# A change to a kernel

A Trainium2 kernel in raw Bass for eight cores. Each change is traced through the code before it is run; then its result is given, and at the end why.

## The inputs

From the reference program:

~~~python
kernel_name = 'mk_prb_d1_jaxref_1024_2c8306'
def setup_inputs(seed: int = 0):
    np.random.seed(seed)
    _w = jnp.asarray
    def _L0_attn_setup():
        import jax, jax.numpy as jnp
        import numpy as np
        B, T, E = (2, 2048, 1024)
        H, DH = (16, 64)
        DKV = 256
        DR = 32
        def _rope(x):
            d = x.shape[-1]
            t = x.shape[-2]
            half = d // 2
            inv = 1.0 / 10000.0 ** (jnp.arange(half, dtype=jnp.float32) / half)
            ang = jnp.arange(t, dtype=jnp.float32)[:, None] * inv[None, :]
            cos, sin = (jnp.cos(ang), jnp.sin(ang))
            x1, x2 = (x[..., :half], x[..., half:])
            return jnp.concatenate([x1 * cos - x2 * sin, x2 * cos + x1 * sin], axis=-1)
        key = jax.random.key(seed)
        ks = jax.random.split(key, 9)
        s = 0.02
        return {'x': jax.random.normal(ks[0], (B, T, E), dtype=jnp.float32), 'Wq': jax.random.normal(ks[1], (E, H * DH), dtype=jnp.float32) * s, 'Wqr': jax.random.normal(ks[2], (E, H * DR), dtype=jnp.float32) * s, 'Wkr': jax.random.normal(ks[3], (E, DR), dtype=jnp.float32) * s, 'Wkvd': jax.random.normal(ks[4], (E, DKV), dtype=jnp.float32) * s, 'Wku': jax.random.normal(ks[5], (DKV, H * DH), dtype=jnp.float32) * s, 'Wvu': jax.random.normal(ks[6], (DKV, H * DH), dtype=jnp.float32) * s, 'Wo': jax.random.normal(ks[7], (E, E), dtype=jnp.float32) * s, 'lobo_log': jnp.zeros((H,), dtype=jnp.float32)}
    _L0_attn_in = _L0_attn_setup()
    def _L0_ffn_setup():
        import jax, jax.numpy as jnp
        import numpy as np
        MANT_BITS = 8
        _PWL_X = jnp.linspace(-4.0, 4.0, 33, dtype=jnp.float32)
        _PWL_Y = 0.5 * _PWL_X * (1.0 + jax.lax.erf(_PWL_X / jnp.sqrt(jnp.float32(2.0))))
        def float2fix(x, mantissa_bits):
            s = jnp.float32(2.0 ** mantissa_bits)
            q = jnp.round(x * s) / s
            return x + jax.lax.stop_gradient(q - x)
        def pwlin_gelu_basic(x, mantissa_bits_in, mantissa_bits_out):
            xq = float2fix(x, mantissa_bits_in)
            y = jnp.interp(xq, _PWL_X, _PWL_Y)
            y = jnp.where(xq > 4.0, xq, jnp.where(xq < -4.0, jnp.float32(0.0), y))
            return float2fix(y, mantissa_bits_out)
        key = jax.random.key(seed)
        k_x, k_w1, k_b1, k_w2, k_b2 = jax.random.split(key, 5)
        dim, ff_dim = (1024, 4096)
        B, S = (32, 512)
        sc1 = 1.0 / np.sqrt(dim)
        sc2 = 1.0 / np.sqrt(ff_dim)
        return {'x': jax.random.normal(k_x, (B, S, dim), dtype=jnp.float32), 'w1': jax.random.uniform(k_w1, (dim, ff_dim), jnp.float32, -sc1, sc1), 'b1': jax.random.uniform(k_b1, (ff_dim,), jnp.float32, -sc1, sc1), 'w2': jax.random.uniform(k_w2, (ff_dim, dim), jnp.float32, -sc2, sc2), 'b2': jax.random.uniform(k_b2, (dim,), jnp.float32, -sc2, sc2)}
    _L0_ffn_in = _L0_ffn_setup()
    _d = {
        "L0_attn_x": _L0_attn_in["x"],
        "L0_attn_Wq": _L0_attn_in["Wq"],
        "L0_attn_Wqr": _L0_attn_in["Wqr"],
        "L0_attn_Wkr": _L0_attn_in["Wkr"],
        "L0_attn_Wkvd": _L0_attn_in["Wkvd"],
        "L0_attn_Wku": _L0_attn_in["Wku"],
        "L0_attn_Wvu": _L0_attn_in["Wvu"],
        "L0_attn_Wo": _L0_attn_in["Wo"],
        "L0_attn_lobo_log": _L0_attn_in["lobo_log"],
        "L0_ffn_w1": _L0_ffn_in["w1"],
        "L0_ffn_b1": _L0_ffn_in["b1"],
        "L0_ffn_w2": _L0_ffn_in["w2"],
        "L0_ffn_b2": _L0_ffn_in["b2"],
    }
    _x0 = _d["L0_attn_x"]
    _d["L0_attn_x"] = jax.random.normal(jax.random.fold_in(jax.random.key(seed), 1), (4, 4096, 1024), dtype=_x0.dtype)
    del _x0
    return _d
~~~

## The kernel

This version passes the check below. Parts that the changes do not touch are left out, as marked.

~~~python
import numpy as np
import ml_dtypes
from contextlib import ExitStack
import concourse.bass as bass
import concourse.mybir as mybir
from concourse.bass_utils import run_bass_kernel_spmd
F32 = mybir.dt.float32
BF16 = mybir.dt.bfloat16
AF = mybir.ActivationFunctionType
ALU = mybir.AluOpType
AX = mybir.AxisListType
B, T, E = 4, 4096, 1024
H = 16
FF = 4096
SCALE96 = float(np.float32(1.0) / np.sqrt(np.float32(96.0), dtype=np.float32))
NEG_BIG = -1.0e20
LN_EPS = 1e-5
ROUND = 49152.0
SEG = 3145728.0
UNITS = 40
PERIODS = 16
def host_tables(half):
# ... lines 23 to 31 left out
    cq = np.ascontiguousarray(np.tile(cos[tok_q].T, (8, 1)))
    sq = np.ascontiguousarray(np.tile(sin[tok_q].T, (8, 1)))
# ... lines 34 to 94 left out
def unit(u):
    for qb in range(4):
        if u < 4 * qb + 4:
            return qb, u, 512 - 128 * max(0, u - 4 * qb)
        u -= 4 * qb + 4
def build_program(nc):
    def din(name, shape):
        return nc.dram_tensor(name, shape, F32, kind="ExternalInput").ap()
    xbd, xtd = din("xb", [T, E]), din("xt", [E, 2048])
# ... lines 104 to 110 left out
    outd = nc.dram_tensor("out", [E, 2048], F32, kind="ExternalOutput").ap()
    w1bf = nc.dram_tensor("w1bf", [FF, E], BF16, kind="Internal").ap()
    w2bf = nc.dram_tensor("w2bf", [FF, E], BF16, kind="Internal").ap()
    wobf = nc.dram_tensor("wobf", [E, E], BF16, kind="Internal").ap()
    rsd = nc.dram_tensor("rsd", [T, 512], F32, kind="Internal").ap()
    keep = ExitStack()
    def sem(name):
        return keep.enter_context(nc.semaphore(name))
    s_bar, s_cst, s_wat = sem("bar"), sem("cst"), sem("wat")
    s_xin = [sem(f"xin{i}") for i in range(4)]
    s_tr = [sem(f"tr{i}") for i in range(4)]
    s_tabq = [sem(f"tabq{i}") for i in range(2)]
    s_tabk = [sem(f"tabk{i}") for i in range(2)]
    s_ln, s_vh, s_pmm, s_pa, s_pd = sem("ln"), sem("vh"), sem("pmm"), sem("pa"), sem("pd")
    s_var, s_std, s_wqt, s_wkt = sem("var"), sem("std"), sem("wqt"), sem("wkt")
    s_ini, s_qh, s_mrow = sem("ini"), [sem("qh0"), sem("qh1")], sem("mrow")
    s_st, s_ex, s_pv, s_yf = sem("st"), sem("ex"), sem("pv"), sem("yf")
    s_rp, s_mx, s_kev, s_mxf, s_tm, s_m3 = (sem("rp"), sem("mx"), sem("kev"),
                                            sem("mxf"), sem("tm"), sem("m3"))
    s_ytr, s_wf, s_row, s_vr = sem("ytr"), sem("wf"), sem("row"), sem("vr")
    s_w1 = [sem(f"w1l{i}") for i in range(4)]
    s_w2 = [sem(f"w2l{i}") for i in range(4)]
    s_wo, s_xt, s_rl = sem("wol"), [sem("xt0"), sem("xt1")], [sem("rl0"), sem("rl1")]
    s_rs, s_os = [sem("rs0"), sem("rs1")], [sem("os0"), sem("os1")]
    s_hmm, s_f, s_g, s_hq = sem("hmm"), sem("fev"), sem("gel"), sem("hq")
    s_v1, s_v2, s_v3, s_v4, s_v5, s_v6 = (sem(f"v{i}") for i in range(1, 7))
    s_out, s_oev, s_oa = sem("outm"), sem("oev"), sem("oa")
    def sb(stack, name, shape, dt):
        return stack.enter_context(nc.sbuf_tensor(name, shape, dt))
    XNQ = sb(keep, "xnTq", [128, 8, 2048], BF16)
    QC = sb(keep, "qc", [128, 8, 2048], BF16)
    c_tile = sb(keep, "c_tile", [128, H], F32)
    b1t, b2t = sb(keep, "b1t", [128, 32], F32), sb(keep, "b2t", [128, 8], F32)
    gb = sb(keep, "biases", [128, 3], F32)
    idn = sb(keep, "idn_sb", [128, 128], F32)
    idb = sb(keep, "idn_bf", [128, 128], BF16)
    tri = sb(keep, "tri_sb", [128, 2, 128], BF16)
    PS = keep.enter_context(nc.psum_tensor("ps", [128, 4096], F32))
    with ExitStack() as pa:
        latent = sb(pa, "latent", [128, 2, T], BF16)
        QR = sb(pa, "qr", [128, 2, 2, 2048], BF16)
        KR = sb(pa, "kr", [128, T], BF16)
        wku = sb(pa, "wku_sb", [128, 2, E], BF16)
        wvu = sb(pa, "wvu_sb", [128, 2, E], BF16)
        with ExitStack() as p:
# ... lines 156 to 159 left out
            SLAB = sb(p, "slab", [128, 2, 8, 256], BF16)
            WKVD = sb(p, "wkvd_sb", [128, 8, 256], BF16)
            WKR = sb(p, "wkr_sb", [128, 8, 64], BF16)
            WQ = sb(p, "wq_sb", [128, 8, 1024], BF16)
            WQR = sb(p, "wqr_sb", [128, 8, 512], BF16)
            CQ, SQ = sb(p, "cq_sb", [128, 2, 512], F32), sb(p, "sq_sb", [128, 2, 512], F32)
            CSK = sb(p, "csk_sb", [64, 2, 512], F32)
            RT = sb(p, "ropetmp", [128, 4, 512], F32)
        with ExitStack() as a:
            KA = sb(a, "ka", [128, 4, T], BF16)
            VA = sb(a, "va", [128, 2, 32, 130], BF16)
            QH = sb(a, "qh", [128, 3, 2048], BF16)
            ET = sb(a, "et", [128, 4, 2, 512], BF16)
            YT = sb(a, "ytok", [128, 2, 16, 128], BF16)
            MX = sb(a, "mx", [128, 16, 8], F32)
            MF = sb(a, "mf", [128, 2, 16], F32)
            M3 = sb(a, "m3", [16, 2, 3, 128], BF16)
            MR = sb(a, "mr", [16, 128], F32)
            RY = sb(a, "ry", [128, 2, 4, 2], F32)
    with ExitStack() as f:
        HQ0 = sb(f, "hq0", [128, 32, 512], BF16)
        WO = sb(f, "wo_sb", [128, 8, 1024], BF16)
        W1C = sb(f, "w1c", [128, 4, 8, 128], BF16)
        W2C = sb(f, "w2c", [128, 4, 8, 128], BF16)
        T1 = sb(f, "t1", [128, 3, 1024], F32)
        T2 = sb(f, "t2", [128, 2, 1024], F32)
        G0 = sb(f, "g0", [128, 2, 1024], F32)
        G1 = sb(f, "g1", [128, 2, 1024], F32)
        XT = sb(f, "xts", [128, 2, 512], F32)
        RL = sb(f, "rl", [128, 2, 512], F32)
        OT = sb(f, "ot", [128, 512], F32)
        OS = sb(f, "os", [128, 2, 512], F32)
    HQ = [HQ0[:], QC[:].rearrange("p a b -> p (a b)").rearrange("p (c t) -> p c t", t=512)]
    PSTEPS = projection_steps()
    PEND = {k: max(c for kind, _, _, c in PSTEPS if kind in k)
            for k in (("lat", "q"), ("kr", "qa", "qb"))}
    RING = ring_steps()
    def pbank(n):
        return PS[:, (n % 8) * 512:(n % 8) * 512 + 512]
    YB = PS[:, 0:260].rearrange("p (t c) -> p t c", c=65)
    def scores(U):
        lo = 512 + (U % 2) * 1024
        return PS[:, lo:lo + 1024].rearrange("p (k c) -> p k c", c=512)
    def ring_bank(slot):
        return PS[:, 2560:3584] if slot == 0 else PS[:, 3584:4096]
    def ring_upto(h, u):
        n = len(RING[h][1])
        done = sum(2 * unit(i)[2] for i in range(u + 1))
        return min(n, -(-n * done * 100 // (34816 * 86)))
    def ring_read(e, h, i):
        for back in (2,):
# ... lines 211 to 219 left out
            else:
                kind, count = RING[hh][1][j][0], RING[hh][1][j][7]
                e.wait_ge(s_mx if kind == "max" else s_kev, count)
    def tr_step(h):
        first, steps = RING[h]
        slot = (first + len(steps)) % 2
        return ring_bank(slot)[0:16, 0:128]
    def stage_end(e, stage):
        e.sem_inc(s_bar, 1)
        e.wait_ge(s_bar, 5 * stage)
    def kv_done(pair):
        return 16 * (pair + 1)
    def sp_program(e):
        def load_x(t):
            e.dma_start(out=xtile[:, t % 4, :], in_=xbd[t * 128:(t + 1) * 128, :]
                        ).then_inc(s_xin[t % 4], 16)
# ... lines 236 to 256 left out
        def load_q(h):
            d = QH[:, h % 3, :]
            r = (h % 8) * 16
            e.dma_start(out=d[0:64, :], in_=QC[(h % 2) * 64:(h % 2) * 64 + 64, h // 2, :]
                        ).then_inc(s_qh[h % 2], 16)
            for part in range(2):
                e.dma_start(out=d[64 + 16 * part:80 + 16 * part, :],
                            in_=QR[r:r + 16, part, h // 8, :]).then_inc(s_qh[h % 2], 16)
        def load_max(h):
            e.wait_ge(s_m3, h + 1)
            for i in range(3):
                e.dma_start(
                    out=QH[112 + i:113 + i, h % 3, :].rearrange("p (t c) -> p t c", c=128),
                    in_=M3[0:16, h % 2, i, :]).then_inc(s_mrow, 16)
# ... lines 271 to 283 left out
                e.dma_start(out=QC[:, pair, :].rearrange("p (k c) -> p k c", c=128),
                            in_=YT[:, pair % 2, :, :], transpose=True).then_inc(s_ytr, 16)
        e.wait_ge(s_ytr, 128)
        for i in range(2):
            e.wait_ge(s_qh[i], 384)
        e.wait_ge(s_mrow, 768)
        stage_end(e, 2)
        e.wait_ge(s_wf, 288)
        def load_w1(tg, fc):
            n = tg * 32 + fc
            if n >= 4:
                e.wait_ge(s_hmm, n - 3)
            e.dma_start(out=W1C[:, n % 4, :, :].rearrange("p a b -> p (a b)"),
                        in_=w1bf[fc * 128:(fc + 1) * 128, :]).then_inc(s_w1[n % 4], 16)
        def load_w2(tg, j):
            n = tg * 32 + j
            if n >= 4:
                m = n - 4
                e.wait_ge(s_oa, m + 1)
            e.dma_start(out=W2C[:, n % 4, :, :].rearrange("p a b -> p (a b)"),
                        in_=w2bf[j * 128:(j + 1) * 128, :]).then_inc(s_w2[n % 4], 16)
        def load_xt(n):
            blk, ft = n // 8, n % 8
            if n >= 2:
                e.wait_ge(s_oev, n - 1)
            e.dma_start(out=XT[:, n % 2, :], in_=xtd[ft * 128:(ft + 1) * 128,
                                                     blk * 512:(blk + 1) * 512]
                        ).then_inc(s_xt[n % 2], 16)
        def load_rs(n):
            if n == 0:
                for i in range(2):
                    e.wait_ge(s_rs[i], 256)
            if n >= 2:
                e.wait_ge(s_oev, 32 + n - 1)
            e.dma_start(out=RL[:, n % 2, :], in_=rsd[n * 128:(n + 1) * 128, :]
                        ).then_inc(s_rl[n % 2], 16)
        load_w1(0, 0)
        for d in range(8):
            e.dma_start(out=WO[:, d, :], in_=wobf[d * 128:(d + 1) * 128, :]
                        ).then_inc(s_wo, 16)
        load_w1(0, 1)
        load_xt(0)
        load_w1(0, 2)
        load_xt(1)
        for j in range(32):
            if j + 3 < 32:
                load_w1(0, j + 3)
            if j + 2 < 32:
                load_xt(j + 2)
        for tg in range(1, 5):
            for j in range(32):
                if tg < 4:
                    load_w1(tg, j)
                load_w2(tg - 1, j)
                if j % 4 == 1:
                    load_rs((tg - 1) * 8 + j // 4)
    def pool_program(e):
        def load_w(dst, src, n, landed):
            e.dma_start(out=dst[:, 0:n, :], in_=src.rearrange("(k p) c -> p k c", p=128)
                        ).then_inc(landed, 16)
        def load_csk(s):
            if s >= 2:
                e.wait_ge(s_pd, next(q[3] for q in PSTEPS if q[0] == "kr" and q[1] == s - 2))
            e.dma_start(out=CSK[:, s % 2, :], in_=cskd[:, s * 512:(s + 1) * 512]
                        ).then_inc(s_tabk[s % 2], 16)
        def load_cs(b):
            if b >= 2:
                e.wait_ge(s_pd, max(q[3] for q in PSTEPS if q[0] == "qa" and q[1] == b - 2))
            for dst, src in ((CQ, cqd), (SQ, sqd)):
                e.dma_start(out=dst[:, b % 2, :], in_=src[:, b * 512:(b + 1) * 512]
                            ).then_inc(s_tabq[b % 2], 16)
# ... lines 355 to 363 left out
        for s in range(8):
            if s == 0:
# ... lines 366 to 369 left out
                for dst, src in ((idb[:], idnd), (idn[:], idnd),
                                 (tri[:].rearrange("p a b -> p (a b)"), trid),
                                 (c_tile[:], lobod), (b1t[:], b1d), (b2t[:], b2d)):
                    e.dma_start(out=dst, in_=src).then_inc(s_cst, 16)
            if s + 2 < 8:
                load_csk(s + 2)
# ... lines 376 to 379 left out
        e.wait_ge(s_wqt, 32)
        e.wait_ge(s_cst, 96)
        for i in range(2):
            e.wait_ge(s_tabk[i], 64)
            e.wait_ge(s_tabq[i], 64)
        stage_end(e, 1)
        e.dma_start(out=ET[96:112, :, :, :].rearrange("p a b c -> p (a b c)")[:, 0:2048],
                    in_=tileqd).then_inc(s_row, 16)
        for hh in range(2):
            e.memset(VA[:, :, :, 65 * hh + 64:65 * hh + 65], 1.0).then_inc(s_ini, 1)
        casts = [(w1bf, w1d, i) for i in range(8)] + [(w2bf, w2d, i) for i in range(8)] \
            + [(wobf, wod, i) for i in range(2)]
        for i, (to, of, j) in enumerate(casts):
            e.wait_ge(s_ex, 32 * i + 8)
            e.dma_start(out=to[j * 512:(j + 1) * 512, :],
                        in_=of[j * 512:(j + 1) * 512, :]).then_inc(s_wf, 16)
        e.wait_ge(s_wf, 288)
        stage_end(e, 2)
        for n in range(32):
            e.wait_ge(s_oev, n + 1)
            blk, ft = n // 8, n % 8
            r = (blk * 8 + ft) * 128
            e.dma_start(out=rsd[r:r + 128, :], in_=OS[:, n % 2, :]).then_inc(s_rs[n % 2], 16)
        for n in range(32):
            blk, ft = n // 8, n % 8
            e.wait_ge(s_oev, 32 + n + 1)
            e.dma_start(out=outd[ft * 128:(ft + 1) * 128, blk * 512:(blk + 1) * 512],
                        in_=OS[:, n % 2, :]).then_inc(s_os[n % 2], 16)
        for i in range(2):
            e.wait_ge(s_os[i], 256)
    def pe_program(e):
        for n, (kind, s, part, _) in enumerate(PSTEPS):
            if n >= 8:
                k8, c8 = PSTEPS[n - 8][0], PSTEPS[n - 8][3]
                e.wait_ge(s_pa if k8 in ("lat", "q") else s_pd, c8)
            if n == 0:
                e.wait_ge(s_wat, 32)
            if kind == "q" and s == 0 and part == 0:
                e.wait_ge(s_wqt, 32)
            if kind == "lat" and part == 0:
                for i in range(4):
                    e.wait_ge(s_tr[i], 16 * (s + 1))
            bank = pbank(n)
            if kind in ("lat", "kr"):
                m = 128 if kind == "lat" else 64
                bv = bank[0:m, :].rearrange("p (i o c) -> p i o c", i=2, o=2)
                for o in range(2):
# ... lines 427 to 434 left out
            else:
                for dc in range(8):
# ... lines 437 to 441 left out
                    ins = e.matmul(bank, wt, XNQ[:, dc, s * 512:(s + 1) * 512],
                                   start=(dc == 0), stop=(dc == 7))
            ins.then_inc(s_pmm, 1)
        e.wait_ge(s_pmm, len(PSTEPS))
        stage_end(e, 1)
        def ring(h, i):
            kind, idx, slot, oi, at, w, _, _ = RING[h][1][i]
            bank = ring_bank(slot)
            ring_read(e, h, i)
            if kind == "max":
                hd = h + 1
                if oi == 0 and at == 0:
                    e.wait_ge(s_qh[hd % 2], 48 * (hd // 2 + 1))
                    e.wait_ge(s_kev, kv_done(hd // 2))
                last = at + w == 256 * (oi + 1)
                for m in range(0, w, 512):
                    wd = min(512, w - m)
                    masked = last and m + wd == w
                    ins = e.matmul(bank[:, m:m + wd],
                                   QH[0:112, hd % 3, oi * 128:(oi + 1) * 128],
                                   KA[0:112, hd % 4, at + m:at + m + wd],
                                   start=True, stop=not masked)
                    if masked:
                        ins = e.matmul(bank[:, m + wd - 256:m + wd - 128], idb[:], tri[:, 0, :],
                                       start=False, stop=True)
            else:
                pair = h // 2 + 1 if h >= 0 else 0
                if idx == 0 and h >= 1:
                    e.wait_ge(s_st, UNITS * h)
                if idx < 8:
                    for lc in range(2):
                        ins = e.matmul(bank[:, 0:512],
                                       wku[:, lc, pair * 128:(pair + 1) * 128],
                                       latent[:, lc, idx * 512:(idx + 1) * 512],
                                       start=(lc == 0), stop=(lc == 1))
                else:
                    for k in range(4):
                        kc = 4 * (idx - 8) + k
                        for lc in range(2):
                            ins = e.matmul(bank[:, k * 128:(k + 1) * 128],
                                           latent[:, lc, kc * 128:(kc + 1) * 128],
                                           wvu[:, lc, pair * 128:(pair + 1) * 128],
                                           start=(lc == 0), stop=(lc == 1))
            ins.then_inc(s_rp, 1)
        def transpose_max(h):
            ring_read(e, h, len(RING[h][1]))
            e.wait_ge(s_mxf, h + 2)
            e.transpose(tr_step(h), MF[:, (h + 1) % 2, :], idn[:]).then_inc(s_tm, 1)
        def weighted(U):
# ... lines 491 to 499 left out
            for k in range(2):
                for t in range(t0, 4):
                    ins = e.matmul(YB[:, t, :], ET[:, U % 4, k, (t - t0) * 128:(t - t0 + 1) * 128],
# ... lines 503 to 505 left out
                                   skip_group_check=True)
            ins.then_inc(s_pv, 1)
        e.wait_ge(s_ini, 9)
        for i in range(len(RING[-1][1])):
            ring(-1, i)
        transpose_max(-1)
        for U in range(UNITS * H):
# ... lines 513 to 519 left out
            for k in range(2):
# ... lines 521 to 525 left out
                if k == 0 and g >= 4 * qb:
                    ins = e.matmul(scores(U)[:, 0, 0:128], idb[:], tri[:, 1, :],
                                   start=False, stop=True)
            ins.then_inc(s_st, 1)
            for i in range(ring_upto(h, u - 1) if u else 0, ring_upto(h, u)):
                ring(h, i)
            if u == 37 and h < H - 1:
                transpose_max(h)
            if U >= 2:
# ... lines 535 to 537 left out
        e.wait_ge(s_pv, UNITS * H)
        stage_end(e, 2)
        def out_bank(n):
            return PS[:, 2048 + (n % 4) * 512:2048 + (n % 4) * 512 + 512]
        def hidden(tg, fc):
            n = tg * 32 + fc
            if n >= 4:
                e.wait_ge(s_f, n - 3)
            e.wait_ge(s_w1[n % 4], 16 * (n // 4 + 1))
            for dc in range(8):
                ins = e.matmul(PS[:, (n % 4) * 512:(n % 4) * 512 + 512], W1C[:, n % 4, dc, :],
                               XNQ[:, dc, tg * 512:(tg + 1) * 512],
                               start=(dc == 0), stop=(dc == 7))
            ins.then_inc(s_hmm, 1)
        def heads_out(n):
            blk, ft = n // 8, n % 8
            if n >= 4:
                e.wait_ge(s_oev, n - 3)
            if n == 0:
                e.wait_ge(s_wo, 128)
            for d in range(8):
                ins = e.matmul(out_bank(n), WO[:, d, ft * 128:(ft + 1) * 128],
                               QC[:, d, blk * 512:(blk + 1) * 512],
                               start=(d == 0), stop=(d == 7))
            ins.then_inc(s_out, 1)
        def second(tg, j):
            ft, g = j // 4, j % 4
            n = 32 + 8 * tg + ft
            m = tg * 32 + j
            if g == 0:
                e.wait_ge(s_oev, n - 3)
            e.wait_ge(s_w2[m % 4], 16 * (m // 4 + 1))
            if ft == 0:
                e.wait_ge(s_hq, tg * 16 + 4 * g + 4)
            for k in range(8):
                ins = e.matmul(out_bank(n), W2C[:, m % 4, k, :], HQ[tg % 2][:, 8 * g + k, :],
                               start=(g == 0 and k == 0), stop=(g == 3 and k == 7))
            ins.then_inc(s_oa, 1)
        for j in range(32):
            hidden(0, j)
            heads_out(j)
        for tg in range(1, 4):
            for j in range(32):
                hidden(tg, j)
                second(tg - 1, j)
        for j in range(32):
            second(3, j)
    def act_program(e):
        def std(t):
            e.wait_ge(s_var, t + 1)
            e.activation(mv[:, t % 4, 2:3], mv[:, t % 4, 1:2], AF.Sqrt, bias=gb[:, 2:3]
                         ).then_inc(s_std, 1)
        for t in range(5):
            std(t)
        for n, (kind, s, part, _) in enumerate(PSTEPS):
            if kind == "lat":
                if part == 0:
                    for t in range(4 * s + 5, min(4 * s + 9, 32)):
                        std(t)
                e.wait_ge(s_pmm, n + 1)
                e.activation(latent[:, part, s * 512:(s + 1) * 512], pbank(n), AF.Copy
                             ).then_inc(s_pa, 1)
            elif kind == "q":
                e.wait_ge(s_pmm, n + 1)
                e.activation(QC[:, part, s * 512:(s + 1) * 512], pbank(n), AF.Copy
                             ).then_inc(s_pa, 1)
        e.wait_ge(s_pa, PEND["lat", "q"])
        stage_end(e, 1)
        e.wait_ge(s_cst, 96)
        e.activation(c_tile[:], c_tile[:], AF.Exp).then_inc(s_ini, 1)
        steps_seen = 0
        def ring(h, i):
            nonlocal steps_seen
            steps_seen += 1
            kind, idx, slot = RING[h][1][i][:3]
            if kind != "kv":
                return
            bank = ring_bank(slot)
            pair = h // 2 + 1 if h >= 0 else 0
            e.wait_ge(s_rp, steps_seen)
            if idx < 8:
                for hh in range(2):
                    ins = e.activation(KA[0:64, (2 * pair + hh) % 4, idx * 512:(idx + 1) * 512],
                                       bank[64 * hh:64 * hh + 64, 0:512], AF.Copy)
            else:
                kc = 4 * (idx - 8)
                dst = VA[:, pair % 2, kc:kc + 4, :].rearrange("p k (h c) -> p k h c", c=65)
                ins = e.activation(dst[:, :, :, 0:64],
                                   bank[:, 0:512].rearrange("p (k h c) -> p k h c", k=4, h=2),
                                   AF.Copy)
            ins.then_inc(s_kev, 1)
        for i in range(len(RING[-1][1])):
            ring(-1, i)
        for U in range(UNITS * H):
# ... lines 632 to 636 left out
            e.activation(ET[:, U % 4, :, 0:w], scores(U)[:, :, 0:w], AF.Exp, scale=SCALE96
                         ).then_inc(s_ex, 1)
            for i in range(ring_upto(h, u - 1) if u else 0, ring_upto(h, u)):
                ring(h, i)
        e.wait_ge(s_ex, UNITS * H)
        stage_end(e, 2)
        def gelu(k):
            e.wait_ge(s_v2, k + 1)
            if k >= 2:
                e.wait_ge(s_hq, k - 1)
            e.activation(G0[:, k % 2, :], T2[:, k % 2, :], AF.Gelu, bias=gb[:, 0:1])
            e.activation(G1[:, k % 2, :], T2[:, k % 2, :], AF.Gelu, bias=gb[:, 1:2]
                         ).then_inc(s_g, 1)
        for k in range(64):
            tg, fp = k // 16, k % 16
            if k >= 3:
                e.wait_ge(s_v5, k - 2)
            for i in range(2):
                n = tg * 32 + 2 * fp + i
                e.wait_ge(s_hmm, n + 1)
                e.activation(T1[:, k % 3, 512 * i:512 * i + 512],
                             PS[:, (n % 4) * 512:(n % 4) * 512 + 512], AF.Identity,
                             bias=b1t[:, 2 * fp + i:2 * fp + i + 1]).then_inc(s_f, 1)
            if k >= 1:
                gelu(k - 1)
        gelu(63)
    def dve_program(e):
        done = 0
        def after(ins):
            nonlocal done
            done += 1
            ins.then_inc(s_vh, 1)
            e.wait_ge(s_vh, done)
        def ln_stats(t):
            b = t % 2
            x = xtile[:, t % 4, :]
            e.wait_ge(s_xin[t % 4], 16 * (t // 4 + 1))
            if t >= 2:
                e.wait_ge(s_var, t - 1)
            e.bn_stats(st[:, b, 0, :], x[:, 0:512])
            after(e.bn_stats(st[:, b, 1, :], x[:, 512:1024]))
            if t >= 4:
                e.wait_ge(s_ln, t - 3)
            e.bn_aggr(mv[:, t % 4, 0:2], st[:, b, :, :]).then_inc(s_var, 1)
        def ln_scale(t):
            e.wait_ge(s_std, t + 1)
            after(e.reciprocal(mv[:, t % 4, 3:4], mv[:, t % 4, 2:3]))
            if t >= 4:
                e.wait_ge(s_tr[t % 4], 16 * (t // 4))
            e.tensor_scalar(xnt[:, t % 4, :], xtile[:, t % 4, :], mv[:, t % 4, 0:1],
                            mv[:, t % 4, 3:4], ALU.subtract, ALU.mult).then_inc(s_ln, 1)
        def rope_k(n, s):
            bank = pbank(n)
            e.wait_ge(s_pmm, n + 1)
            if s >= 1:
                e.wait_ge(s_pd, PSTEPS[n][3] - 1)
            e.wait_ge(s_tabk[s % 2], 16 * (s // 2 + 1))
            e.tensor_tensor(RT[0:32, 0, :], bank[0:32, :], CSK[0:32, s % 2, :], ALU.mult)
            after(e.tensor_tensor(RT[0:32, 1, :], bank[32:64, :], CSK[32:64, s % 2, :],
                                  ALU.mult))
            e.tensor_tensor(KR[64:96, s * 512:(s + 1) * 512], RT[0:32, 0, :],
                            RT[0:32, 1, :], ALU.add).then_inc(s_pd, 1)
        def rope_q(n, b, g):
            lo, hi = pbank(n), pbank(n + 1)
# ... lines 701 to 703 left out
            e.wait_ge(s_tabq[b % 2], 32 * (b // 2 + 1))
            e.tensor_tensor(RT[:, 0, :], lo, c, ALU.mult)
            e.tensor_tensor(RT[:, 1, :], hi, s_, ALU.mult)
            e.tensor_tensor(RT[:, 2, :], hi, c, ALU.mult)
            after(e.tensor_tensor(RT[:, 3, :], lo, s_, ALU.mult))
            e.tensor_tensor(QR[:, 0, g, b * 512:(b + 1) * 512], RT[:, 0, :], RT[:, 1, :],
                            ALU.subtract)
            e.tensor_tensor(QR[:, 1, g, b * 512:(b + 1) * 512], RT[:, 2, :], RT[:, 3, :],
                            ALU.add).then_inc(s_pd, 1)
        def place(kind, s, part):
            return next(n for n, q in enumerate(PSTEPS) if q[:3] == (kind, s, part))
        def ln(t):
            if t < 32:
                ln_stats(t)
            if t >= 1:
                ln_scale(t - 1)
        e.memset(gb[:, 0:1], -SEG)
        e.memset(gb[:, 1:2], -SEG + 0.25)
        after(e.memset(gb[:, 2:3], LN_EPS))
        for t in range(5):
            ln(t)
        for s in range(8):
            for t in range(4 * s + 5, min(4 * s + 9, 33)):
                ln(t)
            rope_k(place("kr", s, 0), s)
# ... lines 729 to 731 left out
        e.wait_ge(s_pd, PEND["kr", "qa", "qb"])
        stage_end(e, 1)
        e.memset(MX[:], -3.0e38)
        for j in range(4):
            ins = e.tensor_copy(KA[64:128, j, :], KR[64:128, :])
            if j > 0:
                ins.then_inc(s_ini, 1)
        e.wait_ge(s_row, 16)
        tq = ET[96:112, :, :, :].rearrange("p a b c -> p (a b c)")[:, 0:2048]
# ... lines 741 to 744 left out
        def ring(h, i):
            nonlocal steps_seen
            steps_seen += 1
            kind, _, slot, oi, at, w, place_, _ = RING[h][1][i]
            if kind != "max":
                return
            e.wait_ge(s_rp, steps_seen)
            e.reduce_max(MX[:, oi, place_:place_ + 1], ring_bank(slot)[:, 0:w], axis=AX.X
                         ).then_inc(s_mx, 1)
        def row_max(h):
            e.wait_ge(s_mx, max(q[7] for q in RING[h][1] if q[0] == "max"))
            if h >= 1:
                e.wait_ge(s_tm, h)
            e.reduce_max(MF[:, (h + 1) % 2, :], MX[:], axis=AX.X).then_inc(s_mxf, 1)
        def split_max(h):
            m = tr_step(h)
            d = M3[:, (h + 1) % 2, :, :]
            e.wait_ge(s_tm, h + 2)
            if h >= 1:
                e.wait_ge(s_mrow, 48 * h)
            after(e.tensor_scalar(d[:, 0, :], m, -1.0, None, ALU.mult))
            after(e.scalar_tensor_tensor(MR[:], m, -1.0, d[:, 0, :], ALU.mult, ALU.subtract))
            after(e.tensor_copy(d[:, 1, :], MR[:]))
            e.tensor_tensor(d[:, 2, :], MR[:], d[:, 1, :], ALU.subtract).then_inc(s_m3, 1)
        def normalise(U):
            h, u = U // UNITS, U % UNITS
            qb, g, w = unit(u)
            if g != 4 * qb + 3:
                return
            n = 4 * h + qb
            r = RY[:, n % 2, :, :]
            e.wait_ge(s_pv, U + 1)
            if n >= 2:
                e.wait_ge(s_yf, n - 1)
            if h >= 4 and h % 2 == 0 and qb == 0:
                e.wait_ge(s_ytr, 16 * (h // 2 - 1))
            after(e.tensor_scalar(r[:, :, 0:1], YB[:, :, 64:65], c_tile[:, h:h + 1], None,
                                  ALU.add))
            after(e.reciprocal(r[:, :, 1:2], r[:, :, 0:1]))
            c = 64 * (h % 2)
            e.tensor_tensor(YT[:, (h // 2) % 2, 4 * qb:4 * qb + 4, c:c + 64],
                            YB[:, :, 0:64], r[:, :, 1:2].broadcast_to((128, 4, 64)),
                            ALU.mult).then_inc(s_yf, 1)
        for i in range(len(RING[-1][1])):
            ring(-1, i)
        row_max(-1)
        split_max(-1)
        for U in range(UNITS * H):
            h, u = U // UNITS, U % UNITS
            if h < H - 1:
                for i in range(ring_upto(h, u - 1) if u else 0, ring_upto(h, u)):
                    ring(h, i)
                if u == 36:
# ... lines 798 to 800 left out
            if U >= 2:
                normalise(U - 2)
        normalise(UNITS * H - 2)
        normalise(UNITS * H - 1)
        e.wait_ge(s_yf, 4 * H)
        stage_end(e, 2)
        def seg_index(k, part):
            a, b = T1[:, k % 3, :], T2[:, k % 2, :]
            if part == 0:
                e.wait_ge(s_f, 2 * k + 2)
                e.tensor_scalar(a, a, ROUND, None, ALU.add).then_inc(s_v1, 1)
            elif part == 1:
                e.wait_ge(s_v1, k + 1)
                if k >= 2:
                    e.wait_ge(s_g, k - 1)
                e.tensor_scalar(b, a, -ROUND - 0.125, SEG, ALU.add, ALU.add).then_inc(s_v2, 1)
            else:
                e.wait_ge(s_v2, k + 1)
                e.scalar_tensor_tensor(a, b, ROUND - SEG, a, ALU.add, ALU.subtract
                                       ).then_inc(s_v3, 1)
        def interpolate(k, part):
            tg, fp = k // 16, k % 16
            a, g0, g1 = T1[:, k % 3, :], G0[:, k % 2, :], G1[:, k % 2, :]
            if part == 0:
                e.wait_ge(s_g, k + 1)
                e.tensor_tensor(g1, g1, g0, ALU.subtract).then_inc(s_v4, 1)
            elif part == 1:
                e.wait_ge(s_v4, k + 1)
                e.wait_ge(s_v3, k + 1)
                e.scalar_tensor_tensor(g1, g1, -4.0, a, ALU.mult, ALU.mult).then_inc(s_v5, 1)
            elif part == 2:
                e.wait_ge(s_v5, k + 1)
                e.tensor_tensor(g0, g1, g0, ALU.add).then_inc(s_v6, 1)
            else:
                e.wait_ge(s_v6, k + 1)
                if tg >= 1:
                    e.wait_ge(s_out if tg == 1 else s_oa, 32 if tg == 1 else 32 * (tg - 1))
                e.tensor_scalar(
                    HQ[tg % 2][:, 2 * fp:2 * fp + 2, :].rearrange("p a b -> p (a b)"),
                    g0, ROUND, -ROUND, ALU.add, ALU.add).then_inc(s_hq, 1)
        def residual(n):
            e.wait_ge(s_out, n + 1)
            e.wait_ge(s_xt[n % 2], 16 * (n // 2 + 1))
            if n >= 2:
                e.wait_ge(s_rs[n % 2], 16 * (n // 2))
            bank = PS[:, 2048 + (n % 4) * 512:2048 + (n % 4) * 512 + 512]
            e.tensor_tensor(OS[:, n % 2, :], bank, XT[:, n % 2, :], ALU.add).then_inc(s_oev, 1)
        def total(n):
            m = 32 + n
            e.wait_ge(s_oa, 4 * n + 4)
            e.wait_ge(s_rl[n % 2], 16 * (n // 2 + 1))
            bank = PS[:, 2048 + (m % 4) * 512:2048 + (m % 4) * 512 + 512]
            ft = n % 8
            if n >= 2:
                e.wait_ge(s_os[n % 2], 16 * (n // 2))
            else:
                e.wait_ge(s_rs[n % 2], 256)
            e.wait_ge(s_oev, m)
            after(e.tensor_scalar(OT[:], bank, b2t[:, ft:ft + 1], ROUND, ALU.add, ALU.add))
            e.scalar_tensor_tensor(OS[:, n % 2, :], OT[:], -ROUND, RL[:, n % 2, :],
                                   ALU.add, ALU.add).then_inc(s_oev, 1)
        for k in range(64):
            tg, fp = k // 16, k % 16
            seg_index(k, 0)
            if k >= 1:
                interpolate(k - 1, 0)
            seg_index(k, 1)
            if k >= 1:
                interpolate(k - 1, 1)
            seg_index(k, 2)
            if k >= 1:
                interpolate(k - 1, 2)
                interpolate(k - 1, 3)
            if tg == 0:
                residual(2 * fp)
                residual(2 * fp + 1)
            elif fp % 2 == 1:
                total((tg - 1) * 8 + fp // 2)
        for part in range(4):
            interpolate(63, part)
        for n in range(24, 32):
            total(n)
    with nc.Block() as blk:
        blk.sync(sp_program)
        blk.tensor(pe_program)
        blk.vector(dve_program)
        blk.scalar(act_program)
        blk.gpsimd(pool_program)
def kernel(L0_attn_x, L0_attn_Wq, L0_attn_Wqr, L0_attn_Wkr, L0_attn_Wkvd,
           L0_attn_Wku, L0_attn_Wvu, L0_attn_Wo, L0_attn_lobo_log,
           L0_ffn_w1, L0_ffn_b1, L0_ffn_w2, L0_ffn_b2):
    def f32(a):
        return np.ascontiguousarray(np.asarray(a, dtype=np.float32))
# ... lines 894 to 899 left out
    base = {
# ... lines 901 to 909 left out
        "lobo_bc": f32(np.tile(np.asarray(L0_attn_lobo_log, np.float32)[None, :], (128, 1))),
# ... lines 911 to 933 left out
~~~

## The check

Each version is built for the chip and then run in the instruction-level simulator with its race detector on. The run must end, and the outputs must be finite and agree with the reference within bounds. A version can fail by a data race, a semaphore race, a deadlock, NaN or inf, wrong values, a read of memory that it has not written, or a refusal by the build. The simulator fills memory that was never written with NaN and refuses most reads of bytes that still belong to an earlier tile. The race detector takes semaphore waits and drains, with what follows from them, as order. Queue order serves between TensorE's matmuls and transposes, except in the row-tile case below; on another engine it does not order a compute instruction's write after an earlier compute instruction's read, whatever the distance. It also counts as data races, when nothing orders them, two engines on one PSUM bank and 32-partition quadrant, reads included; two matmuls from different row tiles of one tiling mode into one bank and quadrant; and two Pool instructions in which different Q7 cores both read or both write the same 16 partitions, the cores being counted from each operand's start partition. A wait on an engine's compute instruction covers its earlier compute instructions. Most reads of SBUF or PSUM bytes last written under another tensor's name are refused, padding included.

## Change 1, to the kernel above

~~~diff
--- before.py
+++ after.py
@@ -128,20 +128,22 @@
     s_rp, s_mx, s_kev, s_mxf, s_tm, s_m3 = (sem("rp"), sem("mx"), sem("kev"),
                                             sem("mxf"), sem("tm"), sem("m3"))
     s_ytr, s_wf, s_row, s_vr = sem("ytr"), sem("wf"), sem("row"), sem("vr")
-    s_w1 = [sem(f"w1l{i}") for i in range(4)]
-    s_w2 = [sem(f"w2l{i}") for i in range(4)]
+    s_w1 = [sem(f"w1l{i}") for i in range(6)]
+    s_w2 = [sem(f"w2l{i}") for i in range(6)]
     s_wo, s_xt, s_rl = sem("wol"), [sem("xt0"), sem("xt1")], [sem("rl0"), sem("rl1")]
     s_rs, s_os = [sem("rs0"), sem("rs1")], [sem("os0"), sem("os1")]
     s_hmm, s_f, s_g, s_hq = sem("hmm"), sem("fev"), sem("gel"), sem("hq")
-    s_v1, s_v2, s_v3, s_v4, s_v5, s_v6 = (sem(f"v{i}") for i in range(1, 7))
-    s_out, s_oev, s_oa = sem("outm"), sem("oev"), sem("oa")
+    s_rnd, s_seg, s_v3, s_v4, s_v5, s_v6 = (sem("rnd"), sem("seg"), sem("v3"), sem("v4"),
+                                            sem("v5"), sem("v6"))
+    s_out, s_oev, s_oa, s_b1 = sem("outm"), sem("oev"), sem("oa"), sem("b1")
     def sb(stack, name, shape, dt):
         return stack.enter_context(nc.sbuf_tensor(name, shape, dt))
     XNQ = sb(keep, "xnTq", [128, 8, 2048], BF16)
     QC = sb(keep, "qc", [128, 8, 2048], BF16)
     c_tile = sb(keep, "c_tile", [128, H], F32)
     b1t, b2t = sb(keep, "b1t", [128, 32], F32), sb(keep, "b2t", [128, 8], F32)
-    gb = sb(keep, "biases", [128, 3], F32)
+    gb = sb(keep, "biases", [128, 5], F32)
+    W1C = sb(keep, "w1c", [128, 6, 8, 128], BF16)
     idn = sb(keep, "idn_sb", [128, 128], F32)
     idb = sb(keep, "idn_bf", [128, 128], BF16)
     tri = sb(keep, "tri_sb", [128, 2, 128], BF16)
@@ -179,8 +181,7 @@
     with ExitStack() as f:
         HQ0 = sb(f, "hq0", [128, 32, 512], BF16)
         WO = sb(f, "wo_sb", [128, 8, 1024], BF16)
-        W1C = sb(f, "w1c", [128, 4, 8, 128], BF16)
-        W2C = sb(f, "w2c", [128, 4, 8, 128], BF16)
+        W2C = sb(f, "w2c", [128, 6, 8, 128], BF16)
         T1 = sb(f, "t1", [128, 3, 1024], F32)
         T2 = sb(f, "t2", [128, 2, 1024], F32)
         G0 = sb(f, "g0", [128, 2, 1024], F32)
@@ -287,56 +288,32 @@
         for i in range(2):
             e.wait_ge(s_qh[i], 384)
         e.wait_ge(s_mrow, 768)
-        stage_end(e, 2)
-        e.wait_ge(s_wf, 288)
         def load_w1(tg, fc):
             n = tg * 32 + fc
-            if n >= 4:
-                e.wait_ge(s_hmm, n - 3)
-            e.dma_start(out=W1C[:, n % 4, :, :].rearrange("p a b -> p (a b)"),
-                        in_=w1bf[fc * 128:(fc + 1) * 128, :]).then_inc(s_w1[n % 4], 16)
+            if n >= 6:
+                e.wait_ge(s_hmm, n - 5)
+            e.dma_start(out=W1C[:, n % 6, :, :].rearrange("p a b -> p (a b)"),
+                        in_=w1bf[fc * 128:(fc + 1) * 128, :]).then_inc(s_w1[n % 6], 16)
         def load_w2(tg, j):
             n = tg * 32 + j
-            if n >= 4:
-                m = n - 4
-                e.wait_ge(s_oa, m + 1)
-            e.dma_start(out=W2C[:, n % 4, :, :].rearrange("p a b -> p (a b)"),
-                        in_=w2bf[j * 128:(j + 1) * 128, :]).then_inc(s_w2[n % 4], 16)
-        def load_xt(n):
-            blk, ft = n // 8, n % 8
-            if n >= 2:
-                e.wait_ge(s_oev, n - 1)
-            e.dma_start(out=XT[:, n % 2, :], in_=xtd[ft * 128:(ft + 1) * 128,
-                                                     blk * 512:(blk + 1) * 512]
-                        ).then_inc(s_xt[n % 2], 16)
-        def load_rs(n):
-            if n == 0:
-                for i in range(2):
-                    e.wait_ge(s_rs[i], 256)
-            if n >= 2:
-                e.wait_ge(s_oev, 32 + n - 1)
-            e.dma_start(out=RL[:, n % 2, :], in_=rsd[n * 128:(n + 1) * 128, :]
-                        ).then_inc(s_rl[n % 2], 16)
-        load_w1(0, 0)
+            if n >= 6:
+                e.wait_ge(s_oa, n - 5)
+            e.dma_start(out=W2C[:, n % 6, :, :].rearrange("p a b -> p (a b)"),
+                        in_=w2bf[j * 128:(j + 1) * 128, :]).then_inc(s_w2[n % 6], 16)
+        e.wait_ge(s_wf, 288)
+        for fc in range(6):
+            load_w1(0, fc)
+        stage_end(e, 2)
         for d in range(8):
             e.dma_start(out=WO[:, d, :], in_=wobf[d * 128:(d + 1) * 128, :]
                         ).then_inc(s_wo, 16)
-        load_w1(0, 1)
-        load_xt(0)
-        load_w1(0, 2)
-        load_xt(1)
-        for j in range(32):
-            if j + 3 < 32:
-                load_w1(0, j + 3)
-            if j + 2 < 32:
-                load_xt(j + 2)
+        for fc in range(6, 32):
+            load_w1(0, fc)
         for tg in range(1, 5):
             for j in range(32):
                 if tg < 4:
                     load_w1(tg, j)
                 load_w2(tg - 1, j)
-                if j % 4 == 1:
-                    load_rs((tg - 1) * 8 + j // 4)
     def pool_program(e):
         def load_w(dst, src, n, landed):
             e.dma_start(out=dst[:, 0:n, :], in_=src.rearrange("(k p) c -> p k c", p=128)
@@ -395,16 +372,33 @@
                         in_=of[j * 512:(j + 1) * 512, :]).then_inc(s_wf, 16)
         e.wait_ge(s_wf, 288)
         stage_end(e, 2)
+        def load_xt(n):
+            blk, ft = n // 8, n % 8
+            e.dma_start(out=XT[:, n % 2, :], in_=xtd[ft * 128:(ft + 1) * 128,
+                                                     blk * 512:(blk + 1) * 512]
+                        ).then_inc(s_xt[n % 2], 16)
+        def load_rs(n):
+            e.dma_start(out=RL[:, n % 2, :], in_=rsd[n * 128:(n + 1) * 128, :]
+                        ).then_inc(s_rl[n % 2], 16)
+        load_xt(0)
+        load_xt(1)
         for n in range(32):
             e.wait_ge(s_oev, n + 1)
-            blk, ft = n // 8, n % 8
-            r = (blk * 8 + ft) * 128
-            e.dma_start(out=rsd[r:r + 128, :], in_=OS[:, n % 2, :]).then_inc(s_rs[n % 2], 16)
+            e.dma_start(out=rsd[n * 128:(n + 1) * 128, :], in_=OS[:, n % 2, :]
+                        ).then_inc(s_rs[n % 2], 16)
+            if n + 2 < 32:
+                load_xt(n + 2)
+        for i in range(2):
+            e.wait_ge(s_rs[i], 256)
+        load_rs(0)
+        load_rs(1)
         for n in range(32):
             blk, ft = n // 8, n % 8
             e.wait_ge(s_oev, 32 + n + 1)
             e.dma_start(out=outd[ft * 128:(ft + 1) * 128, blk * 512:(blk + 1) * 512],
                         in_=OS[:, n % 2, :]).then_inc(s_os[n % 2], 16)
+            if n + 2 < 32:
+                load_rs(n + 2)
         for i in range(2):
             e.wait_ge(s_os[i], 256)
     def pe_program(e):
@@ -543,9 +537,9 @@
             n = tg * 32 + fc
             if n >= 4:
                 e.wait_ge(s_f, n - 3)
-            e.wait_ge(s_w1[n % 4], 16 * (n // 4 + 1))
+            e.wait_ge(s_w1[n % 6], 16 * (n // 6 + 1))
             for dc in range(8):
-                ins = e.matmul(PS[:, (n % 4) * 512:(n % 4) * 512 + 512], W1C[:, n % 4, dc, :],
+                ins = e.matmul(PS[:, (n % 4) * 512:(n % 4) * 512 + 512], W1C[:, n % 6, dc, :],
                                XNQ[:, dc, tg * 512:(tg + 1) * 512],
                                start=(dc == 0), stop=(dc == 7))
             ins.then_inc(s_hmm, 1)
@@ -566,22 +560,20 @@
             m = tg * 32 + j
             if g == 0:
                 e.wait_ge(s_oev, n - 3)
-            e.wait_ge(s_w2[m % 4], 16 * (m // 4 + 1))
+            e.wait_ge(s_w2[m % 6], 16 * (m // 6 + 1))
             if ft == 0:
                 e.wait_ge(s_hq, tg * 16 + 4 * g + 4)
             for k in range(8):
-                ins = e.matmul(out_bank(n), W2C[:, m % 4, k, :], HQ[tg % 2][:, 8 * g + k, :],
+                ins = e.matmul(out_bank(n), W2C[:, m % 6, k, :], HQ[tg % 2][:, 8 * g + k, :],
                                start=(g == 0 and k == 0), stop=(g == 3 and k == 7))
             ins.then_inc(s_oa, 1)
-        for j in range(32):
-            hidden(0, j)
-            heads_out(j)
-        for tg in range(1, 4):
-            for j in range(32):
-                hidden(tg, j)
-                second(tg - 1, j)
-        for j in range(32):
-            second(3, j)
+        for n in range(164):
+            if n < 128:
+                hidden(n // 32, n % 32)
+            if 4 <= n < 36:
+                heads_out(n - 4)
+            elif n >= 36:
+                second((n - 36) // 32, (n - 36) % 32)
     def act_program(e):
         def std(t):
             e.wait_ge(s_var, t + 1)
@@ -640,15 +632,10 @@
                 ring(h, i)
         e.wait_ge(s_ex, UNITS * H)
         stage_end(e, 2)
-        def gelu(k):
-            e.wait_ge(s_v2, k + 1)
-            if k >= 2:
-                e.wait_ge(s_hq, k - 1)
-            e.activation(G0[:, k % 2, :], T2[:, k % 2, :], AF.Gelu, bias=gb[:, 0:1])
-            e.activation(G1[:, k % 2, :], T2[:, k % 2, :], AF.Gelu, bias=gb[:, 1:2]
-                         ).then_inc(s_g, 1)
-        for k in range(64):
+        def evacuate(k):
             tg, fp = k // 16, k % 16
+            if k == 0:
+                e.wait_ge(s_b1, 1)
             if k >= 3:
                 e.wait_ge(s_v5, k - 2)
             for i in range(2):
@@ -657,9 +644,35 @@
                 e.activation(T1[:, k % 3, 512 * i:512 * i + 512],
                              PS[:, (n % 4) * 512:(n % 4) * 512 + 512], AF.Identity,
                              bias=b1t[:, 2 * fp + i:2 * fp + i + 1]).then_inc(s_f, 1)
+        def rounded(k):
+            e.wait_ge(s_f, 2 * k + 2)
+            e.activation(T1[:, k % 3, :], T1[:, k % 3, :], AF.Identity, bias=gb[:, 3:4]
+                         ).then_inc(s_rnd, 1)
+        def segment(k):
+            e.wait_ge(s_rnd, k + 1)
+            if k >= 2:
+                e.wait_ge(s_g, 2 * k - 2)
+                e.wait_ge(s_v3, k - 1)
+            e.activation(T2[:, k % 2, :], T1[:, k % 3, :], AF.Identity, bias=gb[:, 4:5]
+                         ).then_inc(s_seg, 1)
+        def gelu(k, i):
+            e.wait_ge(s_seg, k + 1)
+            if k >= 2:
+                e.wait_ge(s_hq, k - 1)
+            g = (G0, G1)[i]
+            e.activation(g[:, k % 2, :], T2[:, k % 2, :], AF.Gelu, bias=gb[:, i:i + 1]
+                         ).then_inc(s_g, 1)
+        for k in range(65):
+            if k < 64:
+                evacuate(k)
             if k >= 1:
-                gelu(k - 1)
-        gelu(63)
+                gelu(k - 1, 0)
+            if k < 64:
+                rounded(k)
+            if k >= 1:
+                gelu(k - 1, 1)
+            if k < 64:
+                segment(k)
     def dve_program(e):
         done = 0
         def after(ins):
@@ -719,6 +732,8 @@
                 ln_scale(t - 1)
         e.memset(gb[:, 0:1], -SEG)
         e.memset(gb[:, 1:2], -SEG + 0.25)
+        e.memset(gb[:, 3:4], ROUND)
+        e.memset(gb[:, 4:5], SEG - ROUND)
         after(e.memset(gb[:, 2:3], LN_EPS))
         for t in range(5):
             ln(t)
@@ -804,33 +819,26 @@
         normalise(UNITS * H - 1)
         e.wait_ge(s_yf, 4 * H)
         stage_end(e, 2)
-        def seg_index(k, part):
-            a, b = T1[:, k % 3, :], T2[:, k % 2, :]
-            if part == 0:
-                e.wait_ge(s_f, 2 * k + 2)
-                e.tensor_scalar(a, a, ROUND, None, ALU.add).then_inc(s_v1, 1)
-            elif part == 1:
-                e.wait_ge(s_v1, k + 1)
-                if k >= 2:
-                    e.wait_ge(s_g, k - 1)
-                e.tensor_scalar(b, a, -ROUND - 0.125, SEG, ALU.add, ALU.add).then_inc(s_v2, 1)
-            else:
-                e.wait_ge(s_v2, k + 1)
-                e.scalar_tensor_tensor(a, b, ROUND - SEG, a, ALU.add, ALU.subtract
-                                       ).then_inc(s_v3, 1)
+        e.wait_ge(s_cst, 96)
+        e.tensor_scalar(b1t[:], b1t[:], -0.125, None, ALU.add).then_inc(s_b1, 1)
+        def offset(k):
+            e.wait_ge(s_seg, k + 1)
+            a = T1[:, k % 3, :]
+            e.scalar_tensor_tensor(a, T2[:, k % 2, :], ROUND - SEG, a, ALU.add, ALU.subtract
+                                   ).then_inc(s_v3, 1)
         def interpolate(k, part):
             tg, fp = k // 16, k % 16
             a, g0, g1 = T1[:, k % 3, :], G0[:, k % 2, :], G1[:, k % 2, :]
             if part == 0:
-                e.wait_ge(s_g, k + 1)
+                e.wait_ge(s_g, 2 * k + 2)
                 e.tensor_tensor(g1, g1, g0, ALU.subtract).then_inc(s_v4, 1)
             elif part == 1:
                 e.wait_ge(s_v4, k + 1)
                 e.wait_ge(s_v3, k + 1)
-                e.scalar_tensor_tensor(g1, g1, -4.0, a, ALU.mult, ALU.mult).then_inc(s_v5, 1)
+                e.scalar_tensor_tensor(g1, a, -0.125, g1, ALU.add, ALU.mult).then_inc(s_v5, 1)
             elif part == 2:
                 e.wait_ge(s_v5, k + 1)
-                e.tensor_tensor(g0, g1, g0, ALU.add).then_inc(s_v6, 1)
+                e.scalar_tensor_tensor(g0, g1, -4.0, g0, ALU.mult, ALU.add).then_inc(s_v6, 1)
             else:
                 e.wait_ge(s_v6, k + 1)
                 if tg >= 1:
@@ -860,25 +868,24 @@
             e.scalar_tensor_tensor(OS[:, n % 2, :], OT[:], -ROUND, RL[:, n % 2, :],
                                    ALU.add, ALU.add).then_inc(s_oev, 1)
         for k in range(64):
-            tg, fp = k // 16, k % 16
-            seg_index(k, 0)
             if k >= 1:
                 interpolate(k - 1, 0)
-            seg_index(k, 1)
+            offset(k)
             if k >= 1:
                 interpolate(k - 1, 1)
-            seg_index(k, 2)
+            if 2 <= k < 18:
+                residual(2 * k - 4)
             if k >= 1:
                 interpolate(k - 1, 2)
+            if 2 <= k < 18:
+                residual(2 * k - 3)
+            if k >= 20 and k % 2 == 0:
+                total((k - 20) // 2)
+            if k >= 1:
                 interpolate(k - 1, 3)
-            if tg == 0:
-                residual(2 * fp)
-                residual(2 * fp + 1)
-            elif fp % 2 == 1:
-                total((tg - 1) * 8 + fp // 2)
         for part in range(4):
             interpolate(63, part)
-        for n in range(24, 32):
+        for n in range(22, 32):
             total(n)
     with nc.Block() as blk:
         blk.sync(sp_program)
~~~

### Trace

1. The diff in order.
 - Semaphores: `s_w1`, `s_w2` grow to 6; `s_v1`, `s_v2` become `s_rnd`, `s_seg`; `s_b1` is new.
 - `gb` grows to 5 columns; `W1C` moves to `keep` with 6 slots; `W2C` gets 6 slots.
 - SP: W1/W2 ring depth is 6, six W1 loads go ahead of stage barrier 2, and the XT/RL loads leave.
 - Pool: takes `load_xt` and `load_rs`.
 - PE: indices go mod 6, and one loop runs hidden four steps ahead.
 - Act: takes rounding and segment; gelu is split, with two `s_g` increments per k.
 - DVE: two memsets, `b1t` shifted by -0.125, `offset`, new interpolation algebra, residual and total moved.

2. Space. `keep`: 65536 + 64 + 128 + 32 + 20 + 512 + 256 + 512 = 67060, plus W1C 6·8·128·2 = 12288, gives 79348. `pa`: 16384 + 16384 + 8192 + 4096 + 4096 = 49152. Scope `a`: 32768 + 16640 + 12288 + 8192 + 8192 + 512 + 128 + 1536 + 512 + 64 = 80832, so 209332 in all. Scope `p`: the printed tensors are 58368. Lines 156 to 159 are left out; the indices of `xtile` and `xnt` suggest 16384 + 8192, with about 160 for the statistics, giving about 211604. The Trainium skill's SBUF page puts usable space near 208 KiB, 212992 bytes. Both sums are below it, the second by about 1.4 KB and partly on inference. Scope `f` is 112640 + 79348, well under. Roughly 77 semaphores stay below the 256 on the core, of which some are reserved.

3. Early W1 loads. Could they read `w1bf` before the casts land, or overwrite live bytes? `e.wait_ge(s_wf, 288)` precedes them, and 18 casts × 16 = 288, the full count. W1C is now in `keep`, so no attention tensor shares its bytes. Pool's casts wait only on `s_ex`, and nothing Act or PE does before barrier 2 waits on these loads. WO still loads after the barrier.

4. W1/W2 slots. Load n=6 waits `s_hmm >= 1`, so hidden 0 has finished with slot 0; n=127 waits 122, which covers hidden 121 in slot 1. Hidden n waits `16 * (n // 6 + 1)`: 16 for n=5, 32 for n=6. W2 does the same with `s_oa >= n - 5`. Two loads on one semaphore never overlap, because the later one waits for the consumer of the earlier one.

5. Does SP's order starve PE? PE at n=36+j runs `hidden` of W1 index 36+j, then `second` m=j. SP issues W1 index 36+j after W2 index j+3, which needs `s_oa >= j-2`, m=j-3, finished at PE n=33+j. W1 itself needs `s_hmm >= 31+j`. Both are earlier PE steps, so the queues advance. The last loads, W2 96 to 127, need only earlier seconds.

6. Pool transfers. XT 0 and 1 start after barrier 2, when their bytes are free. `load_xt(n+2)` follows `s_oev >= n+1`, so residual n has read slot n%2. Stores go to the same rows as before, since `blk*8+ft` is n. RL loads start after both `s_rs` reach 256, so `rsd` has landed; `load_rs(n+2)` follows `s_oev >= 33+n`, total n. Residual and total still wait for `s_xt`, `s_rl`, `s_rs` and `s_os`. No slot is refilled early.

7. Act buffers. T1 slot k%3: `evacuate(k)` waits `s_v5 >= k-2`, the last reader `interpolate(k-3,1)`, which itself follows `s_v3`, and so `s_seg`, for k-3. `rounded` waits both halves, `2k+2`; `segment` waits `s_rnd`. T2 slot k%2: `s_g >= 2k-2` covers both gelus of k-2, and `s_v3 >= k-1` covers offset k-2. At k=2 the values are 2 and 1. G0 and G1: `s_hq >= k-1` covers interpolation k-2 entirely. The same-engine hand-overs carry waits, as that skill requires of reads after writes.

8. DVE buffers. `offset(k)` waits `s_seg >= k+1`, after Act's read of T1. Part 0 waits `2k+2`, both gelus; part 1 waits `s_v4` and `s_v3`; parts 2 and 3 wait the previous part. OT is rewritten only after `s_oev >= 32+n`. `b1t` is changed after `s_cst >= 96` (six DMAs), and Act waits `s_b1` before its first read. `gb` columns 3 and 4 are set before the `after` memset, whose waited completion covers them.

9. Does the Act/DVE/PE cycle close? DVE k needs `segment(k)` and gelu k-1, both in Act iteration k. Act k needs `s_v5 >= k-2` and `s_hq >= k-2` (gelu k-1), from DVE iteration k-2 at the latest. Residuals 2k-4 and 2k-3 need PE steps 2k and 2k+1; hidden 2k+1 needs `s_f >= 2k-2`, evacuate k-2. At k=2 that means residual 0 and 1, PE 4 and 5, `s_f` 2. At k=17, residual 31 needs PE 35, hence evacuate 15.

10. Totals. At even k from 20, total t=(k-20)/2 needs `s_oa` 4t+4, PE step 39+4t = 2k-1. For t=21, k=62, that is step 123. PE's g=0 wait for tile t+4 is total t, at step 52+4t, later. HQ reuse: index 32 at DVE 33 waits `s_oa` 32, PE step 67, which needs evacuate 31; index 48 at DVE 49 waits 64, PE step 99, evacuate 47. `second(3,3)` needs `s_hq` 64, produced by `interpolate(63,3)` before totals 22 to 31. There is no cycle.

11. PSUM. Hidden uses banks 0 to 3, released by `s_f >= n-3`; outputs use banks 4 to 7, released by `s_oev >= n-3`. At n=32 the wait is 29, residual 28 in the same bank. Act and DVE read separate banks.

12. Values. Subtracting 0.125 early is 32 steps of 1/256, the spacing at 49152, so rounding gives ROUND + xq - 0.125 apart from tiny fp32 effects. Adding SEG-ROUND = 3096576, exact in fp32, rounds to quarters: SEG + x0. `offset` yields x0 - xq + 0.125; part 1 subtracts 0.125 and multiplies by the gelu difference; part 2 multiplies by -4 and adds g0. That is g0 + 4(xq-x0)·diff, as before. A tie at a knot gives the knot's value from either segment. Identity with a `[P,1]` bias is the legal ACTIVATE form already used for b1.

13. Weighing: the riskiest new accesses are the early W1C writes, closed by the `s_wf` wait and W1C's place in `keep`, and the in-place T1 chain, closed by `s_v5`, `s_rnd`, `s_seg` and `s_v3`. No race or cycle was found. The remaining doubt is scope `p`, whose sum rests on left-out lines. The forecast is a pass.

Verdict before the run: it passes the check (chance of passing: 87 in 100).

### Result

The version passed the check. It also gave the right result on a Trainium2 chip.

## Why change 1 passed

A near version deadlocked:

~~~text
DeadlockException: Deadlock detected!
simulate(): machine quiescent with 5 timeline(s) still parked — deadlock:
  Core 0: PE waits for DVE, DVE waits for ACT, ACT waits for PE.
  Core 0: PE is stuck at I-12675 (EventSemaphore, just before kernel.py:567): oev (Sem174) is 28 and must be >= 29. DVE I-17985 (TensorTensor, kernel.py:859) would add 1, but comes 12 instructions after I-17973, where DVE is stuck; 35 more instructions would add to it.
[cut]
~~~

From that version to this one:

~~~diff
--- before.py
+++ after.py
@@ -568,15 +568,11 @@
                                start=(g == 0 and k == 0), stop=(g == 3 and k == 7))
             ins.then_inc(s_oa, 1)
-        for j in range(36):
-            if j < 32:
-                hidden(0, j)
-            if j >= 4:
-                heads_out(j - 4)
-        for tg in range(1, 4):
-            for j in range(32):
-                hidden(tg, j)
-                second(tg - 1, j)
-        for j in range(32):
-            second(3, j)
+        for n in range(164):
+            if n < 128:
+                hidden(n // 32, n % 32)
+            if 4 <= n < 36:
+                heads_out(n - 4)
+            elif n >= 36:
+                second((n - 36) // 32, (n - 36) % 32)
     def act_program(e):
         def std(t):
@@ -873,5 +869,4 @@
                                    ALU.add, ALU.add).then_inc(s_oev, 1)
         for k in range(64):
-            tg, fp = k // 16, k % 16
             if k >= 1:
                 interpolate(k - 1, 0)
@@ -879,20 +874,17 @@
             if k >= 1:
                 interpolate(k - 1, 1)
-            if tg == 0 and fp >= 2:
-                residual(2 * fp - 4)
+            if 2 <= k < 18:
+                residual(2 * k - 4)
             if k >= 1:
                 interpolate(k - 1, 2)
-            if tg == 0 and fp >= 2:
-                residual(2 * fp - 3)
-            if tg == 1 and fp < 2:
-                residual(28 + 2 * fp)
-                residual(29 + 2 * fp)
-            if tg >= 1 and fp % 2 == 1:
-                total((tg - 1) * 8 + fp // 2)
+            if 2 <= k < 18:
+                residual(2 * k - 3)
+            if k >= 20 and k % 2 == 0:
+                total((k - 20) // 2)
             if k >= 1:
                 interpolate(k - 1, 3)
         for part in range(4):
             interpolate(63, part)
-        for n in range(24, 32):
+        for n in range(22, 32):
             total(n)
     with nc.Block() as blk:
~~~

The place most easily broken is PE's passage from `heads_out` to `second`. `second(0, 0)` has n = 32 and waits `s_oev` >= 29, which residual 28 supplies. DVE reaches residual 28 at k = 16, behind `interpolate(15, 0)`, which waits `s_g` >= 32. Act issues `gelu(15, ...)` after `evacuate(16)`, which needs `s_hmm` >= 34, that is hidden index 33.

In this version `if n < 128:` / `hidden(n // 32, n % 32)` runs index 33 at step 33, and `second(0, 0)` comes at step 36.

The near version issued `hidden(tg, j)` and then `second(tg - 1, j)`, so index 33 stood behind `second(0, 0)`. The message fits: `oev` 28 must be >= 29, and PE, DVE and ACT wait in a ring. In that version's DVE loop, from the `s_g` wait of `interpolate(15, 0)` to the add of `residual(28 + 2 * fp)` is 12 instructions, the gap from I-17973 to I-17985. The 35 further increments are residuals 29 to 31 and 32 totals.

The rule, from the code: an in-order queue cannot pass a wait whose supplier needs later work of that queue. The older kernel reached residual 28 at k = 14, ahead of that need.

The trace in hindsight. The forecast was right. Step 9 came nearest to the deciding edge, with "hidden 2k+1 needs `s_f >= 2k-2`, evacuate k-2"; step 10 covered the totals. The deciding edge was only half closed: step 11 notes "the wait is 29, residual 28" for bank reuse, without tracing residual 28 back through Act to hidden 33. "There is no cycle" in step 10 also left unchecked the `s_hq` waits of `second` for tg 0 to 2 and the residual waits of tiles 0 to 3. The run settles both. Step 2's sum for scope `p` rested on left-out lines; the build accepted the space.

To carry over. When one engine's loop is moved ahead of another's by a skew, trace each backward wait at the phase change, here the first `second` on residual 28, through every engine to the PE step it needs, and confirm that step is issued earlier.
